# Opening degree-sum units of row blocks 4 to 7 moved to accumulating DMAs, per-block step tables re-timed, and the last rows' final work redistributed

A Trainium2 kernel in raw Bass, reviewed for correctness before it was run.

## The reference

~~~python
import numpy as np
import jax
import jax.numpy as jnp
def _softmax(x, axis=-1):
    return jax.nn.softmax(x, axis=axis)
def _gelu(x):
    return jax.nn.gelu(x, approximate=True)
def _silu(x):
    return jax.nn.silu(x)
def _sigmoid(x):
    return jax.nn.sigmoid(x)
def _layernorm(x, axis=-1, eps=1e-05):
    m = jnp.mean(x, axis=axis, keepdims=True)
    v = jnp.var(x, axis=axis, keepdims=True)
    return (x - m) / jnp.sqrt(v + eps)
def _scatter_add(tgt, idx, src, axis=0):
    return tgt.at[idx].add(src)
def _segment_sum(src, seg, n):
    return jax.ops.segment_sum(src, seg, n)
kernel_name = 'mk_adj_preln_d1_adj_r2_568cc6'
def setup_inputs(seed: int=0):
    np.random.seed(seed)
    _w = jnp.asarray
    def _rec_inputs():
        import jax
        import jax.numpy as jnp
        _gk = jax.random.key(seed)
        x = 7.22e-05 + 1 * jax.random.normal(jax.random.fold_in(_gk, 1), (4096, 256), jnp.float32)
        _a = jax.random.bernoulli(jax.random.fold_in(_gk, 2), 0.000488281, (4096, 4096))
        _a = jnp.logical_or(_a, jnp.eye(4096, dtype=bool))
        _af = _a.astype(jnp.float32)
        _af = _af * jax.random.uniform(jax.random.fold_in(_gk, 3), (4096, 4096), jnp.float32, 0.05, 1)
        adj = _af
        return (x, adj)
    x, adj = _rec_inputs()
    def _L0_gnn_setup():
        import jax, jax.numpy as jnp
        import numpy as np
        N = 8192
        F_IN = 256
        F_OUT = 256
        key = jax.random.key(seed)
        k = jax.random.split(key, 6)
        h = jax.random.normal(k[0], (N, F_IN), dtype=jnp.float32)
        adj = jax.random.uniform(k[1], (N, N), dtype=jnp.float32)
        W_neigh = jax.random.normal(k[2], (F_OUT, F_IN), dtype=jnp.float32) * (1.0 / np.sqrt(F_IN))
        b_neigh = jax.random.normal(k[3], (F_OUT,), dtype=jnp.float32) * 0.01
        W_self = jax.random.normal(k[4], (F_OUT, F_IN), dtype=jnp.float32) * (1.0 / np.sqrt(F_IN))
        b_self = jax.random.normal(k[5], (F_OUT,), dtype=jnp.float32) * 0.01
        return {'h': h, 'adj': adj, 'W_neigh': W_neigh, 'b_neigh': b_neigh, 'W_self': W_self, 'b_self': b_self}
    _L0_gnn_all = _L0_gnn_setup()
    _L0_gnn_in = {k: v for k, v in _L0_gnn_all.items() if k in ('W_neigh', 'b_neigh', 'W_self', 'b_self')}
    del _L0_gnn_all
    return {'x': x, 'adj': adj, 'L0_gnn_W_neigh': _L0_gnn_in['W_neigh'], 'L0_gnn_b_neigh': _L0_gnn_in['b_neigh'], 'L0_gnn_W_self': _L0_gnn_in['W_self'], 'L0_gnn_b_self': _L0_gnn_in['b_self']}
def reference(x, adj, L0_gnn_W_neigh, L0_gnn_b_neigh, L0_gnn_W_self, L0_gnn_b_self):
    import jax
    import jax.numpy as jnp
    def _L0_gnn_ref(h, adj, W_neigh, b_neigh, W_self, b_self):
        import jax, jax.numpy as jnp
        import numpy as np
        N = 8192
        F_IN = 256
        F_OUT = 256
        deg = jnp.sum(adj, axis=1, keepdims=True) + 1e-05
        adj_norm = adj / deg
        h_neigh = adj_norm @ h
        out = h_neigh @ W_neigh.T + b_neigh + h @ W_self.T + b_self
        return jax.nn.relu(out)
    h = jnp.maximum(_layernorm(x, axis=-1), 0.0)
    x = x + _L0_gnn_ref(h, adj, L0_gnn_W_neigh, L0_gnn_b_neigh, L0_gnn_W_self, L0_gnn_b_self)
    return x
_drawn_inputs = setup_inputs
def setup_inputs(seed=0):
    import zlib
    import numpy as np
    out = dict(_drawn_inputs(seed))
    spreads = {}
    factors = {'L0_gnn_b_neigh': 8.0, 'L0_gnn_b_self': 8.0}
    for name, (base, spread) in spreads.items():
        noise = np.random.default_rng([zlib.crc32(name.encode()), seed]).standard_normal(out[name].shape)
        drawn = base * np.exp(spread * noise) if base else spread * noise
        out[name] = jnp.asarray(drawn.astype(out[name].dtype))
    for name, factor in factors.items():
        out[name] = (out[name] * factor).astype(out[name].dtype)
    return out
~~~

## The kernel before

This version passed the check below.

~~~python
from contextlib import ExitStack
import concourse.bass as bass
from concourse import mybir
P = 128
ALU = mybir.AluOpType
ACT = mybir.ActivationFunctionType
AX = mybir.AxisListType
F32 = mybir.dt.float32
F32R = mybir.dt.float32r
LN_EPS = 1e-5
DEG_EPS = 1e-5
RAW = 6
RING = 4
UJ = 2
UI = 4
WARM = 9
def gnn_layer(nc, x, adj, wn, ws, bn, bs, out):
    _, T, F = x.shape
    Q, U, _, _, _ = adj.shape
    KC = F // P
    R = UI * P
    S = Q * U
    assert U * UJ == T and Q * UI == T and F == 2 * P and Q % 2 == 0 and Q == 8 and U == 16
    order = [(s % 2, s // 2) for s in range(2 * U - 4)] + [(q, u) for q in range(2) for u in range(U - 2, U)]
    order += [(s // U, s % U) for s in range(2 * U, S)]
    last_unit = [max(s for s in range(S) if order[s][0] == q) for q in range(Q)]
    PAIRS = T // 2
    by_dma = [(0, 0), (0, 1), (0, 3), (0, 5), (0, 7), (1, 0), (0, 9), (0, 11)] + [(1, u) for u in (1, 2, 4, 6, 8, 10)]
    dma_from = [5, 8, 11, 15, 18, 20, 22, 25, 27, 29, 31, 34, 37, 40]
    by_vector = [order[s] not in by_dma for s in range(S)]
    vector_added = [sum(by_vector[:s + 1]) for s in range(S)]
    first_added = [min(s for s in range(S) if order[s][0] == q and by_vector[s]) for q in range(Q)]
    own_at = [40, 57, 67, 77, 87, 97, 107, 123]
    weigh_at = [42, 59, 69, 79, 89, 99, 114, 130]
    square_at = [30, 49] + [o - 10 for o in own_at[2:]]
    moves = [2, 3] + [2] * (Q - 2)
    degrees_at = [w + 1 for w in weigh_at[:-1]]
    product_at = [31, 46, 61, 71] + [last_unit[q] + 3 for q in range(4, Q)]
    fold_at = [30, 33] + [last_unit[q] + 1 for q in range(2, Q - 1)]
    halves_at = [(32, 35), (48, 49)]
    flip_at = [37, 50, 55, 66] + [last_unit[q] + 2 for q in range(4, Q - 1)]
    runs_at = [38, 51, 64, 73] + [last_unit[q] + 4 for q in range(4, Q - 1)]
    norm_at = [0, 0, 1, 2] + [2 * p - 5 for p in range(4, PAIRS)]
    make_at = [0, 2, 3] + [2 * p - 2 for p in range(3, PAIRS - 1)] + [2 * PAIRS - 5]
    split_at = [0, 2, 3] + [2 * p - 1 for p in range(3, PAIRS - 1)] + [2 * PAIRS - 4]
    with ExitStack() as ctx:
        def sb(name, shape, dt=F32):
            return ctx.enter_context(nc.sbuf_tensor(name, shape, dt))
        def sem(name):
            return ctx.enter_context(nc.semaphore(name))
        x_sb = sb("x_sb", [P, T, F])
        h_hi = sb("h_hi", [P, T, F], F32R)
        h_lo = sb("h_lo", [P, T, F], F32R)
        adj_raw = sb("adj_raw", [P, RAW, UJ, R])
        adj_hi = sb("adj_hi", [P, RING, UJ, R], F32R)
        adj_lo = sb("adj_lo", [P, RING, UJ, R], F32R)
        shared = sb("shared", [P, 4, UI * F])
        h_row = shared[:, 0, :].rearrange("p (r a f) -> p r a f", r=2, a=2)
        own = shared[:, 1, :].rearrange("p (t f) -> p t f", t=UI)
        total_dma = shared[:, 2:4, :].rearrange("p q (a r) -> p q a r", a=UJ)
        w_hi = sb("w_hi", [P, KC, 2, F], F32R)
        w_lo = sb("w_lo", [P, KC, 2, F], F32R)
        p_hi = sb("p_hi", [P, KC, R], F32R)
        p_lo = sb("p_lo", [P, KC, R], F32R)
        ht = sb("ht", [P, 2, UI, KC, P], F32R)
        total = sb("total", [P, 2, UJ, R])
        sums = sb("sums", [P, 2, R])
        fold = sb("fold", [P, P])
        in_quarter = sb("in_quarter", [P, UI, 4])
        part = sb("part", [P, R // 32])
        picked = sb("picked", [P, UI, 4])
        b_sum = sb("b_sum", [P, 1, F])
        stats = sb("stats", [P, T, 6])
        mv = sb("mv", [P, T, 2])
        rstd = sb("rstd", [P, T])
        shift = sb("shift", [P, T])
        consts = sb("consts", [P, 3, 2])
        deg = sb("deg", [P, 3, UI])
        w_raw = own[:, :, :].rearrange("p (k w) f -> p k w f", w=2)
        b_raw = sums[:, 0, :].rearrange("p (b f) -> p b f", b=2)
        banks = ctx.enter_context(nc.psum_tensor("banks", [P, 8, 512], F32))
        s_x = [sem(f"x_pair_loaded{n}") for n in range(PAIRS)]
        s_x1 = sem("x_second_tile_loaded")
        s_w = sem("w_loaded")
        s_b = sem("b_loaded")
        s_raw = [sem(f"adj_raw_loaded{r}") for r in range(RAW)]
        s_h0 = sem("first_tiles_of_h_ready")
        s_warm = sem("warm_zeroed")
        s_var = sem("first_tiles_variances")
        s_first = sem("first_tiles_offsets")
        s_fold = sem("fold_step_done")
        s_quarter = sem("in_quarter_ready")
        s_flipped = sem("sums_flipped")
        s_part = sem("part_sums_ready")
        s_consts = sem("consts_ready")
        s_whi = sem("w_hi_ready")
        s_wlo = sem("w_lo_ready")
        s_bsum = sem("b_sum_ready")
        s_stats = sem("stats_done")
        s_mv = sem("mv_done")
        s_rstd = sem("rstd_step_done")
        s_minus = sem("minus_means_ready")
        s_norm = sem("norm_ready")
        s_h = sem("h_pair_ready")
        s_hhi = sem("h_hi_ready")
        s_hlo = sem("h_lo_ready")
        s_hi = sem("adj_hi_ready")
        s_lo = sem("adj_lo_ready")
        s_add = sem("unit_added")
        s_dadd = [sem(f"unit_added_by_dma{q}") for q in range(2)]
        s_used = sem("adj_unit_used")
        s_half = sem("first_feature_half_complete")
        s_phi = sem("p_hi_ready")
        s_plo = sem("p_lo_ready")
        s_square = sem("h_squares_turned")
        s_ht = sem("h_turned")
        s_own = sem("own_product_done")
        s_owned = sem("own_product_taken")
        s_ownb = sem("own_with_bias")
        s_folded = sem("total_folded")
        s_both = sem("dma_half_joined")
        s_sums = sem("degree_sums_joined")
        s_summed = sem("degrees_summed")
        s_deg = sem("degree_step_done")
        s_rdeg = sem("rdeg_ready")
        s_weighed = sem("weighed")
        s_joined = sem("rows_joined")
        s_relu = sem("relu_ready")
        s_final = sem("rows_final")
        s_last = sem("last_rows_joined")
        s_tail = [sem(f"last_rows_final{b}") for b in range(UI)]
        s_out = sem("out_stored")
        MAIN = [[0, 1], [2, 3]]
        SMALL = [4, 5]
        SUMMED = 7
        TAIL = [4, 5, 0, 1]
        block = ctx.enter_context(nc.Block())
        @block.sync
        def _(sp):
            def load_x(p):
                sp.dma_start(x_sb[:, 2 * p:2 * p + 2, :], x[:, 2 * p:2 * p + 2, :]).then_inc(s_x[p], 16)
            def load_unit(s):
                q, u = order[s]
                if s >= RAW:
                    old = s - RAW
                    if old == 0:
                        sp.wait_ge(s_used, 1)
                    else:
                        sp.wait_ge(s_hi, old)
                        sp.wait_ge(s_lo, old)
                    if by_vector[old]:
                        sp.wait_ge(s_add, vector_added[old])
                sp.dma_start(adj_raw[:, s % RAW, :, :], adj[q, u, :, :, :]).then_inc(s_raw[s % RAW], 16)
            def store_rows(q):
                rows = slice(q * UI, (q + 1) * UI)
                sp.wait_ge(s_final, q + 1)
                sp.dma_start(out[:, rows, :], x_sb[:, rows, :]).then_inc(s_out, 16)
            sp.dma_start(x_sb[:, 0, :], x[:, 0, :]).then_inc(s_x[0], 16)
            for s in range(S):
                load_unit(s)
                if s in (2, 3, 4):
                    load_x(s)
                if s >= 7 and s % 2 == 1 and (s + 3) // 2 < PAIRS:
                    load_x((s + 3) // 2)
                if s == 9:
                    sp.dma_start(w_raw[:, :, 0, :], wn).then_inc(s_w, 16)
                if s == 11:
                    sp.dma_start(w_raw[:, :, 1, :], ws).then_inc(s_w, 16)
                if s == 13:
                    sp.dma_start(b_raw[:, 0, :], bn.broadcast_to([P, F])).then_inc(s_b, 16)
                    sp.dma_start(b_raw[:, 1, :], bs.broadcast_to([P, F])).then_inc(s_b, 16)
                for q in range(Q - 1):
                    if s == weigh_at[q] + 12:
                        store_rows(q)
            for b in (3, 0, 1):
                row = slice((Q - 1) * UI + b, (Q - 1) * UI + b + 1)
                sp.wait_ge(s_tail[b], 1)
                sp.dma_start(out[:, row, :], x_sb[:, row, :]).then_inc(s_out, 16)
            sp.wait_ge(s_out, 16 * (Q - 1 + UI))
        @block.gpsimd
        def _(pool):
            def norm(p):
                cols = slice(2 * p, 2 * p + 2)
                pool.wait_ge(s_mv, p + 2)
                nc.gpsimd.tensor_tensor(rstd[:, cols], mv[:, cols, 1], consts[:, 0, :], ALU.add).then_inc(s_rstd, 1)
                pool.wait_ge(s_rstd, 2 * p)
                nc.gpsimd.tensor_tensor(rstd[:, cols], rstd[:, cols], consts[:, 1, :], ALU.pow).then_inc(s_rstd, 1)
                nc.gpsimd.tensor_tensor(shift[:, cols], mv[:, cols, 0], consts[:, 2, :], ALU.mult).then_inc(s_minus, 1)
                pool.wait_ge(s_rstd, 2 * p + 1)
                pool.wait_ge(s_minus, p - 1)
                nc.gpsimd.tensor_tensor(shift[:, cols], shift[:, cols], rstd[:, cols], ALU.mult).then_inc(s_norm, 1)
            def add_unit(n):
                q, u = by_dma[n]
                prior = sum(by_dma[m][0] == q for m in range(n))
                pool.wait_ge(s_used, dma_from[n])
                if prior >= 1:
                    pool.wait_ge(s_dadd[q], 16 * prior)
                    pool.dma_start(total_dma[:, q, :, :], adj[q, u, :, :, :], accum_op=ALU.add).then_inc(s_dadd[q], 16)
                else:
                    pool.dma_start(total_dma[:, q, :, :], adj[q, u, :, :, :]).then_inc(s_dadd[q], 16)
            def make_fold(part):
                if part == 0:
                    nc.gpsimd.memset(fold[:, :], 0.0).then_inc(s_fold, 1)
                for n in range(4 * part, 4 + 3 * part):
                    pool.wait_ge(s_fold, n + 1)
                    nc.gpsimd.affine_select(out=fold[:, :], in_=fold[:, :], compare_op=ALU.not_equal, fill=1.0,
                                            base=32 * n - 96, pattern=[[-1, P]], channel_multiplier=1).then_inc(s_fold, 1)
            def add_bias(q):
                pool.wait_ge(s_owned, q + 1)
                if q == 0:
                    pool.wait_ge(s_bsum, 1)
                nc.gpsimd.tensor_tensor(own[:, :, :], own[:, :, :], b_sum[:, :, :].broadcast_to([P, UI, F]), ALU.add) \
                  .then_inc(s_ownb, 1)
            def add_x(q):
                rows = slice(q * UI, (q + 1) * UI)
                pool.wait_ge(s_relu, q + 1)
                nc.gpsimd.tensor_tensor(x_sb[:, rows, :], x_sb[:, rows, :], own[:, :, :], ALU.add).then_inc(s_final, 1)
            for n, value in enumerate((LN_EPS, -0.5, -1.0)):
                nc.gpsimd.memset(consts[:, n, :], value).then_inc(s_consts, 1)
            make_fold(0)
            pool.wait_ge(s_consts, 3)
            for n, cols in enumerate((slice(0, 1), slice(1, 2), slice(2, 4))):
                pool.wait_ge(s_var, n + 1)
                nc.gpsimd.tensor_tensor(rstd[:, cols], rstd[:, cols], consts[:, 1, 0:cols.stop - cols.start], ALU.pow) \
                  .then_inc(s_rstd, 1)
                if n == 0:
                    make_fold(1)
            for s in range(S):
                for p in range(2, PAIRS):
                    if s == norm_at[p]:
                        norm(p)
                for n in range(len(by_dma)):
                    if s == dma_from[n] + 3:
                        add_unit(n)
                for q in range(Q):
                    if s == own_at[q] + 5 and q < Q - 1:
                        add_bias(q)
                    if s == weigh_at[q] + 7 and q < Q - 1:
                        add_x(q)
            add_bias(Q - 1)
            for t in range(2):
                row = (Q - 1) * UI + t
                pool.wait_ge(s_relu, Q + t)
                nc.gpsimd.tensor_tensor(x_sb[:, row, :], x_sb[:, row, :], own[:, t, :], ALU.add).then_inc(s_tail[t], 1)
        @block.scalar
        def _(act):
            def split_unit(s):
                act.wait_ge(s_raw[s % RAW], 16 * (s // RAW + 1))
                if s >= RING:
                    act.wait_ge(s_used, s - RING + 1)
                nc.scalar.activation(adj_hi[:, s % RING, :, :], adj_raw[:, s % RAW, :, :], ACT.Copy).then_inc(s_hi, 1)
            def normalise(t, slot):
                return nc.scalar.activation(slot, x_sb[:, t, :], ACT.Relu, bias=shift[:, t:t + 1], scale=rstd[:, t:t + 1])
            def make_h(p):
                if p == 1:
                    act.wait_ge(s_first, 3)
                else:
                    act.wait_ge(s_norm, p - 1)
                    act.wait_ge(s_hlo, p - 1)
                    if p == 2:
                        act.wait_ge(s_used, 1)
                normalise(2 * p, h_row[:, p % 2, 0, :])
                normalise(2 * p + 1, h_row[:, p % 2, 1, :]).then_inc(s_h, 1)
            def make_first_h():
                for a in range(2):
                    act.wait_ge(s_first, a + 1)
                    normalise(a, h_row[:, 0, a, :]).then_inc(s_h0, 1)
            def split_h(p):
                act.wait_ge(*((s_h0, 2) if p == 0 else (s_h, p)))
                nc.scalar.activation(h_hi[:, 2 * p:2 * p + 2, :], h_row[:, p % 2, :, :], ACT.Copy).then_inc(s_hhi, 1)
            def move_squares(q, n):
                act.wait_ge(s_square, 4 * q + 4)
                if q >= 1:
                    act.wait_ge(s_own, 2 * q)
                low = 1 if q == 0 else 3
                rows = slice(32 * (n // 4), 32 * (n // 4) + 32)
                feats = slice(32 * (n % 4), 32 * (n % 4) + 32)
                nc.scalar.activation(ht[feats, :, :, :, rows].rearrange("p l t k r -> p l (t k) r"),
                                     shared[rows, 0:low + 1:low, :].rearrange("p l (n f) -> p l n f", f=P)[:, :, :, feats],
                                     ACT.Copy).then_inc(s_ht, 1)
            def take_own(q):
                act.wait_ge(s_own, 2 * q + 2)
                if q >= 1:
                    act.wait_ge(s_final, q)
                nc.scalar.activation(own[:, 0:2, :], banks[:, SMALL[0], :].rearrange("p (t f) -> p t f", t=2), ACT.Copy)
                nc.scalar.activation(own[:, 2:4, :], banks[:, SMALL[1], :].rearrange("p (t f) -> p t f", t=2), ACT.Copy) \
                  .then_inc(s_owned, 1)
            def product_high(q):
                if q >= 1:
                    act.wait_ge(s_weighed, 2 * q)
                for k in range(KC):
                    if k == 0:
                        act.wait_ge(s_half, q + 1)
                    else:
                        act.wait_ge(s_used, last_unit[q] + 1)
                    nc.scalar.activation(p_hi[:, k, :], banks[:, MAIN[q % 2][k], :], ACT.Copy).then_inc(s_phi, 1)
            def relu(q):
                act.wait_ge(s_joined, q + 1)
                nc.scalar.activation(own[:, :, :], own[:, :, :], ACT.Relu).then_inc(s_relu, 1)
            act.wait_ge(s_consts, 1)
            nc.scalar.dma_start(x_sb[:, 1, :], x[:, 1, :]).then_inc(s_x1, 16)
            nc.scalar.dma_start(x_sb[:, 2:4, :], x[:, 2:4, :]).then_inc(s_x[1], 16)
            make_first_h()
            split_h(0)
            for s in range(1, S):
                split_unit(s)
                for p in range(1, PAIRS):
                    if s == make_at[p]:
                        make_h(p)
                    if s == split_at[p]:
                        split_h(p)
                if s == 28:
                    act.wait_ge(s_w, 32)
                    nc.scalar.activation(w_hi[:, :, :, :], w_raw[:, :, :, :], ACT.Copy).then_inc(s_whi, 1)
                for q in range(Q):
                    for n in range(16):
                        if s == square_at[q] + 2 + n // moves[q]:
                            move_squares(q, n)
                    if s == own_at[q] + 4:
                        take_own(q)
                    if s == product_at[q]:
                        product_high(q)
                    if s == weigh_at[q] + 6:
                        relu(q)
            product_high(Q - 1)
            for t in range(2):
                act.wait_ge(s_last, t + 1)
                nc.scalar.activation(own[:, t, :], own[:, t, :], ACT.Relu).then_inc(s_relu, 1)
            act.wait_ge(s_tail[2], 1)
            row = slice((Q - 1) * UI + 2, (Q - 1) * UI + 3)
            nc.scalar.dma_start(out[:, row, :], x_sb[:, row, :]).then_inc(s_out, 16)
        @block.vector
        def _(dve):
            def statistics(tiles, need):
                for t in tiles:
                    last = nc.vector.bn_stats(stats[:, t, :], x_sb[:, t, :])
                last.then_inc(s_stats, 1)
                dve.wait_ge(s_stats, need)
                for t in tiles:
                    last = nc.vector.bn_aggr(mv[:, t, :], stats[:, t, :])
                last.then_inc(s_mv, 1)
            def pair_statistics(p):
                dve.wait_ge(s_x[p], 16)
                statistics((2 * p, 2 * p + 1), p + 2)
            def first_variances(cols, n):
                dve.wait_ge(s_mv, n)
                nc.vector.tensor_scalar(rstd[:, cols], mv[:, cols, 1], LN_EPS, None, ALU.add).then_inc(s_var, 1)
            def first_offsets(cols, n):
                dve.wait_ge(s_rstd, n)
                nc.vector.scalar_tensor_tensor(out=shift[:, cols], in0=mv[:, cols, 0], scalar=-1.0, in1=rstd[:, cols],
                                               op0=ALU.mult, op1=ALU.mult).then_inc(s_first, 1)
            def split_h(p):
                dve.wait_ge(s_hhi, p + 1)
                nc.vector.tensor_tensor(h_lo[:, 2 * p:2 * p + 2, :], h_row[:, p % 2, :, :],
                                        h_hi[:, 2 * p:2 * p + 2, :].bitcast(F32), ALU.subtract).then_inc(s_hlo, 1)
            def split_unit(s):
                r = s % RING
                dve.wait_ge(s_hi, s)
                if s >= RING:
                    dve.wait_ge(s_used, s - RING + 1)
                nc.vector.tensor_tensor(adj_lo[:, r, :, :], adj_raw[:, s % RAW, :, :], adj_hi[:, r, :, :].bitcast(F32),
                                        ALU.subtract).then_inc(s_lo, 1)
            def add_unit(s):
                q, u = order[s]
                if s == first_added[q]:
                    if q >= 2:
                        dve.wait_ge(s_folded, q - 1)
                    nc.vector.tensor_copy(total[:, q % 2, :, :], adj_raw[:, s % RAW, :, :]).then_inc(s_add, 1)
                else:
                    dve.wait_ge(s_add, vector_added[s] - 1)
                    nc.vector.tensor_tensor(total[:, q % 2, :, :], total[:, q % 2, :, :], adj_raw[:, s % RAW, :, :],
                                            ALU.add).then_inc(s_add, 1)
            def fold_sums(q):
                dve.wait_ge(s_add, vector_added[last_unit[q]])
                if q == 0:
                    dve.wait_ge(s_bsum, 1)
                if q >= 2:
                    dve.wait_ge(s_flipped, q - 1)
                nc.vector.tensor_tensor(sums[:, q % 2, :], total[:, q % 2, 0, :], total[:, q % 2, 1, :], ALU.add) \
                  .then_inc(s_folded, 1)
            def join_half(q, a):
                dve.wait_ge(s_dadd[q], 16 * sum(b == q for b, _ in by_dma))
                if a == 0:
                    dve.wait_ge(s_folded, q + 1)
                else:
                    dve.wait_ge(s_both, 2 * q + 1)
                nc.vector.tensor_tensor(sums[:, q % 2, :], sums[:, q % 2, :], total_dma[:, q, a, :], ALU.add) \
                  .then_inc(s_both, 1)
            def flip_sums(q):
                if q < 2:
                    dve.wait_ge(s_both, 2 * q + 2)
                else:
                    dve.wait_ge(s_folded, q + 1)
                if q >= 1:
                    dve.wait_ge(s_part, q)
                nc.vector.transpose(total_dma[:, 0, 0, :], sums[:, q % 2, :]).then_inc(s_flipped, 1)
            def sum_runs(q):
                dve.wait_ge(s_flipped, q + 1)
                if q >= 1:
                    dve.wait_ge(s_summed, q)
                nc.vector.tensor_reduce(part[:, :], total_dma[:, 0, 0, :].rearrange("p (c s) -> p c s", s=32), AX.X, ALU.add) \
                  .then_inc(s_part, 1)
            def turn_squares(q, part):
                if part == 0:
                    if q == 0:
                        dve.wait_ge(s_hhi, PAIRS)
                        dve.wait_ge(s_hlo, PAIRS)
                    else:
                        dve.wait_ge(s_ht, 16 * q)
                elif q == 0:
                    dve.wait_ge(s_wlo, 1)
                elif q == 1:
                    dve.wait_ge(s_both, 4)
                source = (h_hi, h_lo)[part]
                place = 0 if part == 0 else 1 if q == 0 else 3
                for n in range(2):
                    tiles = slice(q * UI + 2 * n, q * UI + 2 * n + 2)
                    nc.vector.transpose(shared[:, place, n * 2 * F:(n + 1) * 2 * F],
                                        source[:, tiles, :].bitcast(F32).rearrange("p t f -> p (t f)")).then_inc(s_square, 1)
            def product_low(q):
                for k in range(KC):
                    dve.wait_ge(s_phi, 2 * q + k + 1)
                    nc.vector.tensor_tensor(p_lo[:, k, :], banks[:, MAIN[q % 2][k], :], p_hi[:, k, :].bitcast(F32),
                                            ALU.subtract).then_inc(s_plo, 1)
            def degrees(q):
                dve.wait_ge(s_summed, q + 1)
                if q == 0:
                    dve.wait_ge(s_quarter, 5)
                nc.vector.tensor_tensor(picked[:, :, :], banks[:, SUMMED, 0:R // 32].rearrange("p (t n) -> p t n", n=4),
                                        in_quarter[:, :, :], ALU.mult).then_inc(s_deg, 1)
                dve.wait_ge(s_deg, 3 * q + 1)
                nc.vector.tensor_reduce(deg[:, 2, :], picked[:, :, :], AX.X, ALU.add).then_inc(s_deg, 1)
                dve.wait_ge(s_deg, 3 * q + 2)
                nc.vector.tensor_scalar(deg[:, 0, :], deg[:, 2, :], DEG_EPS, None, ALU.add).then_inc(s_deg, 1)
                dve.wait_ge(s_deg, 3 * q + 3)
                nc.vector.reciprocal(deg[:, 1, :], deg[:, 0, :]).then_inc(s_rdeg, 1)
            def join_rows(q):
                dve.wait_ge(s_weighed, 2 * q + 2)
                dve.wait_ge(s_ownb, q + 1)
                dve.wait_ge(s_rdeg, q + 1)
                for t in range(UI):
                    last = nc.vector.scalar_tensor_tensor(
                        out=own[:, t, :], in0=banks[:, SMALL[t // 2], (t % 2) * F:(t % 2 + 1) * F],
                        scalar=deg[:, 1, t:t + 1], in1=own[:, t, :], op0=ALU.mult, op1=ALU.add)
                last.then_inc(s_joined, 1)
            nc.vector.memset(p_hi[:, 0, :].bitcast(F32), 0.0).then_inc(s_warm, 1)
            nc.vector.memset(in_quarter[:, :, :], 0.0).then_inc(s_quarter, 1)
            dve.wait_ge(s_quarter, 1)
            for n in range(4):
                nc.vector.memset(in_quarter[32 * n:32 * n + 32, :, n], 1.0).then_inc(s_quarter, 1)
            dve.wait_ge(s_x[0], 16)
            statistics((0,), 1)
            first_variances(slice(0, 1), 1)
            dve.wait_ge(s_x1, 16)
            statistics((1,), 2)
            first_variances(slice(1, 2), 2)
            first_offsets(slice(0, 1), 1)
            first_offsets(slice(1, 2), 2)
            pair_statistics(1)
            first_variances(slice(2, 4), 3)
            split_h(0)
            first_offsets(slice(2, 4), 3)
            split_unit(1)
            pair_statistics(2)
            split_unit(2)
            split_h(1)
            pair_statistics(3)
            for s in range(3, S):
                if s < T and (s % 2 == 0 and s < T - 2 or s == T - 3):
                    split_h(order[s][1])
                split_unit(s)
                for p in range(4, PAIRS):
                    if s == norm_at[p]:
                        pair_statistics(p)
                if by_vector[s]:
                    add_unit(s)
                if s == 29:
                    dve.wait_ge(s_whi, 1)
                    nc.vector.tensor_tensor(w_lo[:, :, :, :], w_raw[:, :, :, :], w_hi[:, :, :, :].bitcast(F32),
                                            ALU.subtract).then_inc(s_wlo, 1)
                    dve.wait_ge(s_b, 32)
                    nc.vector.tensor_tensor(b_sum[:, 0, :], b_raw[:, 0, :], b_raw[:, 1, :], ALU.add).then_inc(s_bsum, 1)
                for q in range(Q):
                    if s == square_at[q]:
                        turn_squares(q, 0)
                    if s == square_at[q] + 1:
                        turn_squares(q, 1)
                    if s == product_at[q]:
                        product_low(q)
                for q in range(Q - 1):
                    if s == fold_at[q]:
                        fold_sums(q)
                    for a in range(2):
                        if q < 2 and s == halves_at[q][a]:
                            join_half(q, a)
                    if s == flip_at[q]:
                        flip_sums(q)
                    if s == runs_at[q]:
                        sum_runs(q)
                for q in range(Q):
                    if s == weigh_at[q] + 4:
                        degrees(q)
                    if s == weigh_at[q] + 5:
                        join_rows(q)
            fold_sums(Q - 1)
            flip_sums(Q - 1)
            sum_runs(Q - 1)
            degrees(Q - 1)
            product_low(Q - 1)
            dve.wait_ge(s_ownb, Q)
            dve.wait_ge(s_rdeg, Q)
            for t in range(UI):
                dve.wait_ge(s_weighed, 2 * (Q - 1) + t + 1)
                nc.vector.scalar_tensor_tensor(out=own[:, t, :], in0=banks[:, TAIL[t], 0:F], scalar=deg[:, 1, t:t + 1],
                                               in1=own[:, t, :], op0=ALU.mult, op1=ALU.add).then_inc(s_last, 1)
            for t in range(2, UI):
                row = (Q - 1) * UI + t
                dve.wait_ge(s_last, t + 1)
                nc.vector.scalar_tensor_tensor(out=x_sb[:, row, :], in0=own[:, t, :], scalar=0.0, in1=x_sb[:, row, :],
                                               op0=ALU.max, op1=ALU.add).then_inc(s_tail[t], 1)
        @block.tensor
        def _(pe):
            def first_unit():
                for a in range(UJ):
                    pe.wait_ge(s_raw[0], 16)
                    pe.wait_ge(s_h0, a + 1)
                    for k in range(KC):
                        done = nc.tensor.matmul(banks[:, MAIN[0][k], :], h_row[:, 0, a, k * P:(k + 1) * P],
                                                adj_raw[:, 0, a, :], start=(a == 0), stop=False)
                done.then_inc(s_used, 1)
            def add_unit(s):
                q, u = order[s]
                r = s % RING
                if u == 0 and q >= 2:
                    pe.wait_ge(s_plo, 2 * (q - 1))
                for stage, (m, part) in enumerate(((h_hi, adj_hi), (h_lo, adj_hi), (h_hi, adj_lo))):
                    if stage == 0:
                        pe.wait_ge(s_hi, s)
                        if s < T:
                            pe.wait_ge(s_hhi, u + 1)
                    elif stage == 1:
                        if s < T:
                            pe.wait_ge(s_hlo, u + 1)
                    else:
                        pe.wait_ge(s_lo, s)
                    for k in range(KC):
                        for a in range(UJ):
                            j = UJ * u + a
                            done = nc.tensor.matmul(banks[:, MAIN[q % 2][k], :], m[:, j, k * P:(k + 1) * P], part[:, r, a, :],
                                                    start=(j == 0 and stage == 0), stop=False)
                done.then_inc(s_used, 1)
            def close_block(s):
                q, u = order[s]
                r = s % RING
                if s < T:
                    pe.wait_ge(s_hlo, u + 1)
                pe.wait_ge(s_lo, s)
                for k in range(KC):
                    bank = banks[:, MAIN[q % 2][k], :]
                    feats = slice(k * P, (k + 1) * P)
                    for a in range(UJ):
                        j = UJ * u + a
                        nc.tensor.matmul(bank, h_hi[:, j, feats], adj_hi[:, r, a, :], start=False, stop=False)
                        nc.tensor.matmul(bank, h_lo[:, j, feats], adj_hi[:, r, a, :], start=False, stop=False)
                        done = nc.tensor.matmul(bank, h_hi[:, j, feats], adj_lo[:, r, a, :], start=False, stop=(a == UJ - 1))
                    if k == 0:
                        done.then_inc(s_half, 1)
                done.then_inc(s_used, 1)
            def close_last(k):
                bank = banks[:, MAIN[(Q - 1) % 2][k], :]
                feats = slice(k * P, (k + 1) * P)
                for s in (S - 2, S - 1):
                    pe.wait_ge(s_lo, s)
                    for a in range(UJ):
                        j = UJ * order[s][1] + a
                        last = s == S - 1 and a == UJ - 1
                        nc.tensor.matmul(bank, h_hi[:, j, feats], adj_hi[:, s % RING, a, :], start=False, stop=False)
                        nc.tensor.matmul(bank, h_lo[:, j, feats], adj_hi[:, s % RING, a, :], start=False, stop=False)
                        done = nc.tensor.matmul(bank, h_hi[:, j, feats], adj_lo[:, s % RING, a, :], start=False, stop=last)
                if k == 0:
                    done.then_inc(s_half, 1)
                else:
                    done.then_inc(s_used, 2)
            def own_product(q):
                pe.wait_ge(s_ht, 16 * q + 16)
                if q == 0:
                    pe.wait_ge(s_wlo, 1)
                else:
                    pe.wait_ge(s_joined, q)
                for t in range(UI):
                    for k in range(KC):
                        for n, (part, w) in enumerate(((0, w_hi), (0, w_lo), (1, w_hi))):
                            last = nc.tensor.matmul(banks[:, SMALL[t // 2], (t % 2) * F:(t % 2 + 1) * F], ht[:, part, t, k, :],
                                                    w[:, k, 1, :], start=(k == 0 and n == 0), stop=(k == KC - 1 and n == 2))
                    if t % 2 == 1:
                        last.then_inc(s_own, 1)
            def sum_degrees(q):
                pe.wait_ge(s_part, q + 1)
                if q == 0:
                    pe.wait_ge(s_fold, 8)
                else:
                    pe.wait_ge(s_deg, 3 * q)
                nc.tensor.matmul(banks[:, SUMMED, 0:R // 32], fold[:, :], part[:, :], start=True, stop=True) \
                  .then_inc(s_summed, 1)
            def weigh(q):
                pe.wait_ge(s_plo, 2 * q + 2)
                pe.wait_ge(s_owned, q + 1)
                for t in range(UI):
                    cols = slice(t * P, (t + 1) * P)
                    for k in range(KC):
                        for n, (m, w) in enumerate(((p_hi, w_hi), (p_hi, w_lo), (p_lo, w_hi))):
                            last = nc.tensor.matmul(banks[:, SMALL[t // 2], (t % 2) * F:(t % 2 + 1) * F], m[:, k, cols],
                                                    w[:, k, 0, :], start=(k == 0 and n == 0), stop=(k == KC - 1 and n == 2))
                    if t % 2 == 1:
                        last.then_inc(s_weighed, 1)
            def weigh_last():
                pe.wait_ge(s_owned, Q)
                for k in range(KC):
                    pe.wait_ge(s_plo, 2 * (Q - 1) + k + 1)
                    for t in range(UI):
                        cols = slice(t * P, (t + 1) * P)
                        for n, (m, w) in enumerate(((p_hi, w_hi), (p_hi, w_lo), (p_lo, w_hi))):
                            last = nc.tensor.matmul(banks[:, TAIL[t], 0:F], m[:, k, cols], w[:, k, 0, :],
                                                    start=(k == 0 and n == 0), stop=(k == KC - 1 and n == 2))
                        if k == KC - 1:
                            last.then_inc(s_weighed, 1)
            pe.wait_ge(s_warm, 1)
            for _ in range(WARM):
                nc.tensor.matmul(banks[:, SMALL[0], :], p_hi[:, 0, 0:P], p_hi[:, 0, :], start=True, stop=True)
            first_unit()
            for s in range(1, S - 2):
                if s in last_unit:
                    close_block(s)
                else:
                    add_unit(s)
                for q in range(Q):
                    if s == own_at[q]:
                        own_product(q)
                    if s == weigh_at[q]:
                        weigh(q)
                    if q < Q - 1 and s == degrees_at[q]:
                        sum_degrees(q)
            close_last(0)
            sum_degrees(Q - 1)
            close_last(1)
            weigh_last()
def kernel(x, adj, L0_gnn_W_neigh, L0_gnn_b_neigh, L0_gnn_W_self, L0_gnn_b_self):
    import numpy as np
    import concourse.bacc as bacc
    from concourse.bass_utils import run_bass_kernel_spmd
    x, adj, wn, bn, ws, bs = (np.asarray(a) for a in (
        x, adj, L0_gnn_W_neigh, L0_gnn_b_neigh, L0_gnn_W_self, L0_gnn_b_self))
    N, F = x.shape
    T, Q, U = N // P, N // (UI * P), N // (UJ * P)
    def turned_weights(w):
        return w.T.reshape(F // P, P, F).transpose(1, 0, 2)
    arrays = {
        "x_in": x.reshape(T, P, F).transpose(1, 0, 2),
        "adj_in": adj.reshape(Q, UI * P, U, UJ, P).transpose(0, 2, 4, 3, 1),
        "w_neigh": turned_weights(wn),
        "w_self": turned_weights(ws),
        "b_neigh": bn.reshape(1, F),
        "b_self": bs.reshape(1, F),
    }
    arrays = {name: np.ascontiguousarray(a) for name, a in arrays.items()}
    nc = bacc.Bacc("TRN2", target_bir_lowering=False, num_devices=1)
    args = [nc.dram_tensor(name, a.shape, mybir.dt.from_np(a.dtype), kind="ExternalInput").ap()
            for name, a in arrays.items()]
    args.append(nc.dram_tensor("rows_out", (P, T, F), F32, kind="ExternalOutput").ap())
    gnn_layer(nc, *args)
    result = run_bass_kernel_spmd(nc, [arrays], core_ids=[0])
    rows = result.results[0]["rows_out"]
    return np.ascontiguousarray(rows.transpose(1, 0, 2)).reshape(N, F)
~~~

## The change

The change takes work off the vector engine. For row blocks 4 to 7, the first four adjacency units of the degree sum are now added into `total` by GpSimd DMAs: a plain copy, then three accumulating ones, issued while the previous block is multiplied. The vector engine joins at the fifth unit. The step tables for own products, weighing, squares, products and runs are moved to suit the freed time, and `take_own` runs one step earlier. At the end, only row tile 0 goes through ScalarE and GpSimd, and the vector engine finishes tiles 1 to 3.

~~~diff
--- before.py
+++ after.py
@@ -26,21 +26,23 @@
     last_unit = [max(s for s in range(S) if order[s][0] == q) for q in range(Q)]
     PAIRS = T // 2
     by_dma = [(0, 0), (0, 1), (0, 3), (0, 5), (0, 7), (1, 0), (0, 9), (0, 11)] + [(1, u) for u in (1, 2, 4, 6, 8, 10)]
     dma_from = [5, 8, 11, 15, 18, 20, 22, 25, 27, 29, 31, 34, 37, 40]
-    by_vector = [order[s] not in by_dma for s in range(S)]
+    pre = {q: [(q, u) for u in range(4)] for q in range(4, Q)}
+    pre_from = [(16 * (q - 1) + d, q, n) for q in pre for n, d in enumerate((2, 6, 10, 13))]
+    by_vector = [order[s] not in by_dma and order[s] not in pre.get(order[s][0], []) for s in range(S)]
     vector_added = [sum(by_vector[:s + 1]) for s in range(S)]
     first_added = [min(s for s in range(S) if order[s][0] == q and by_vector[s]) for q in range(Q)]
-    own_at = [40, 57, 67, 77, 87, 97, 107, 123]
-    weigh_at = [42, 59, 69, 79, 89, 99, 114, 130]
-    square_at = [30, 49] + [o - 10 for o in own_at[2:]]
+    own_at = [40, 56, 68, 79, 89, 98, 108, 123]
+    weigh_at = [44, 60, 72, 83, 93, 102, 114, 130]
+    square_at = [30, 48] + [o - 10 for o in own_at[2:]]
     moves = [2, 3] + [2] * (Q - 2)
     degrees_at = [w + 1 for w in weigh_at[:-1]]
-    product_at = [31, 46, 61, 71] + [last_unit[q] + 3 for q in range(4, Q)]
+    product_at = [31, 46, 62, 74, 85] + [last_unit[q] + 3 for q in range(5, Q)]
     fold_at = [30, 33] + [last_unit[q] + 1 for q in range(2, Q - 1)]
     halves_at = [(32, 35), (48, 49)]
     flip_at = [37, 50, 55, 66] + [last_unit[q] + 2 for q in range(4, Q - 1)]
-    runs_at = [38, 51, 64, 73] + [last_unit[q] + 4 for q in range(4, Q - 1)]
+    runs_at = [38, 51, 65, 77, 88] + [last_unit[q] + 4 for q in range(5, Q - 1)]
     norm_at = [0, 0, 1, 2] + [2 * p - 5 for p in range(4, PAIRS)]
     make_at = [0, 2, 3] + [2 * p - 2 for p in range(3, PAIRS - 1)] + [2 * PAIRS - 5]
     split_at = [0, 2, 3] + [2 * p - 1 for p in range(3, PAIRS - 1)] + [2 * PAIRS - 4]
     with ExitStack() as ctx:
@@ -107,8 +109,9 @@
         s_hi = sem("adj_hi_ready")
         s_lo = sem("adj_lo_ready")
         s_add = sem("unit_added")
         s_dadd = [sem(f"unit_added_by_dma{q}") for q in range(2)]
+        s_pre = [sem(f"first_units_added_by_dma{b}") for b in range(2)]
         s_used = sem("adj_unit_used")
         s_half = sem("first_feature_half_complete")
         s_phi = sem("p_hi_ready")
         s_plo = sem("p_lo_ready")
@@ -171,9 +174,9 @@
                     sp.dma_start(b_raw[:, 1, :], bs.broadcast_to([P, F])).then_inc(s_b, 16)
                 for q in range(Q - 1):
                     if s == weigh_at[q] + 12:
                         store_rows(q)
-            for b in (3, 0, 1):
+            for b in (0, 1, 3):
                 row = slice((Q - 1) * UI + b, (Q - 1) * UI + b + 1)
                 sp.wait_ge(s_tail[b], 1)
                 sp.dma_start(out[:, row, :], x_sb[:, row, :]).then_inc(s_out, 16)
             sp.wait_ge(s_out, 16 * (Q - 1 + UI))
@@ -197,8 +200,16 @@
                     pool.wait_ge(s_dadd[q], 16 * prior)
                     pool.dma_start(total_dma[:, q, :, :], adj[q, u, :, :, :], accum_op=ALU.add).then_inc(s_dadd[q], 16)
                 else:
                     pool.dma_start(total_dma[:, q, :, :], adj[q, u, :, :, :]).then_inc(s_dadd[q], 16)
+            def add_ahead(at, q, n):
+                pool.wait_ge(s_used, at)
+                if n == 0:
+                    pool.wait_ge(s_folded, q - 1)
+                    pool.dma_start(total[:, q % 2, :, :], adj[q, n, :, :, :]).then_inc(s_pre[q % 2], 16)
+                else:
+                    pool.wait_ge(s_pre[q % 2], 64 * (q // 2 - 2) + 16 * n)
+                    pool.dma_start(total[:, q % 2, :, :], adj[q, n, :, :, :], accum_op=ALU.add).then_inc(s_pre[q % 2], 16)
             def make_fold(part):
                 if part == 0:
                     nc.gpsimd.memset(fold[:, :], 0.0).then_inc(s_fold, 1)
                 for n in range(4 * part, 4 + 3 * part):
@@ -231,18 +242,20 @@
                         norm(p)
                 for n in range(len(by_dma)):
                     if s == dma_from[n] + 3:
                         add_unit(n)
+                for at, q, n in pre_from:
+                    if s == at + 2:
+                        add_ahead(at, q, n)
                 for q in range(Q):
                     if s == own_at[q] + 5 and q < Q - 1:
                         add_bias(q)
                     if s == weigh_at[q] + 7 and q < Q - 1:
                         add_x(q)
             add_bias(Q - 1)
-            for t in range(2):
-                row = (Q - 1) * UI + t
-                pool.wait_ge(s_relu, Q + t)
-                nc.gpsimd.tensor_tensor(x_sb[:, row, :], x_sb[:, row, :], own[:, t, :], ALU.add).then_inc(s_tail[t], 1)
+            row = (Q - 1) * UI
+            pool.wait_ge(s_relu, Q)
+            nc.gpsimd.tensor_tensor(x_sb[:, row, :], x_sb[:, row, :], own[:, 0, :], ALU.add).then_inc(s_tail[0], 1)
         @block.scalar
         def _(act):
             def split_unit(s):
                 act.wait_ge(s_raw[s % RAW], 16 * (s // RAW + 1))
@@ -315,18 +328,17 @@
                 for q in range(Q):
                     for n in range(16):
                         if s == square_at[q] + 2 + n // moves[q]:
                             move_squares(q, n)
-                    if s == own_at[q] + 4:
+                    if s == min(own_at[q] + 3, S - 1):
                         take_own(q)
                     if s == product_at[q]:
                         product_high(q)
                     if s == weigh_at[q] + 6:
                         relu(q)
             product_high(Q - 1)
-            for t in range(2):
-                act.wait_ge(s_last, t + 1)
-                nc.scalar.activation(own[:, t, :], own[:, t, :], ACT.Relu).then_inc(s_relu, 1)
+            act.wait_ge(s_last, 1)
+            nc.scalar.activation(own[:, 0, :], own[:, 0, :], ACT.Relu).then_inc(s_relu, 1)
             act.wait_ge(s_tail[2], 1)
             row = slice((Q - 1) * UI + 2, (Q - 1) * UI + 3)
             nc.scalar.dma_start(out[:, row, :], x_sb[:, row, :]).then_inc(s_out, 16)
         @block.vector
@@ -361,9 +373,13 @@
                 nc.vector.tensor_tensor(adj_lo[:, r, :, :], adj_raw[:, s % RAW, :, :], adj_hi[:, r, :, :].bitcast(F32),
                                         ALU.subtract).then_inc(s_lo, 1)
             def add_unit(s):
                 q, u = order[s]
-                if s == first_added[q]:
+                if s == first_added[q] and q in pre:
+                    dve.wait_ge(s_pre[q % 2], 64 * (q // 2 - 1))
+                    nc.vector.tensor_tensor(total[:, q % 2, :, :], total[:, q % 2, :, :], adj_raw[:, s % RAW, :, :],
+                                            ALU.add).then_inc(s_add, 1)
+                elif s == first_added[q]:
                     if q >= 2:
                         dve.wait_ge(s_folded, q - 1)
                     nc.vector.tensor_copy(total[:, q % 2, :, :], adj_raw[:, s % RAW, :, :]).then_inc(s_add, 1)
                 else:
@@ -512,9 +528,9 @@
             for t in range(UI):
                 dve.wait_ge(s_weighed, 2 * (Q - 1) + t + 1)
                 nc.vector.scalar_tensor_tensor(out=own[:, t, :], in0=banks[:, TAIL[t], 0:F], scalar=deg[:, 1, t:t + 1],
                                                in1=own[:, t, :], op0=ALU.mult, op1=ALU.add).then_inc(s_last, 1)
-            for t in range(2, UI):
+            for t in range(1, UI):
                 row = (Q - 1) * UI + t
                 dve.wait_ge(s_last, t + 1)
                 nc.vector.scalar_tensor_tensor(out=x_sb[:, row, :], in0=own[:, t, :], scalar=0.0, in1=x_sb[:, row, :],
                                                op0=ALU.max, op1=ALU.add).then_inc(s_tail[t], 1)
~~~

## The check

The check is the build for the chip, then a run in the instruction-level simulator with its race detector on. The run must end, and the outputs must be finite and agree with the reference within bounds. The ways it can end:

A. it passes
B. a data race: two accesses to the same memory (SBUF, PSUM or DRAM) that nothing orders, a PSUM bank conflict among them
C. a semaphore race: a wait that different increments can meet, or an increment or clear that is not ordered with a wait and can change what the wait sees
D. deadlock or hang: instructions wait on each other for ever, whether the build finds the cycle, the simulator stops, or the run times out
E. NaN or inf turns up in an output or on the way
F. wrong values: finite, but they differ from the reference by more than the check allows
G. a read of memory that was never written or still holds another tile's data, or an access out of bounds
H. the build refuses the kernel: no space, an operand or instruction that the hardware rules do not allow, or a check of the builder such as low-precision accumulation
I. the chip stops the program with an error

## The review, before the run

**Accumulating DMAs into `total`.** The first DMA for block q waits `pool.wait_ge(s_folded, q - 1)`, so `fold_sums(q-2)` has read the same half. Later ones wait `64 * (q // 2 - 2) + 16 * n`. That is 16, 32, 48 for q=4 and 5, and 80, 96, 112 for q=6 and 7. Totals are 64 and 128, matching the vector wait `64 * (q // 2 - 1)`. The second round of increments on each semaphore is ordered behind the first round's vector wait through `s_folded`. Safe.

**Counts in `s_add`.** `by_vector` excludes the pre units, so `first_added[q]` is 16q+4 for q≥4. The new branch increments `s_add` once, and SP only waits on it when `by_vector[old]`. Consistent.

**Shapes.** `adj[q, n]` and `total[:, q % 2]` are both [128, 2, 512] fp32. Safe.

**Tail.** `s_relu` gets seven increments in the loop and one after, meeting `wait_ge(s_relu, Q)`. Each `s_tail` entry has one producer: GpSimd for tile 0, VectorE for tiles 1 to 3. Safe.

**PE against the moved tables.**
- `weigh` at 44, 60, 72, 83, 93, 102, 114 follows `product_low` at 31, 46, 62, 74, 85, 98, 114. Safe.
- `take_own` at 43, 59, 71, 82, 92, 101, 111, 126 follows `own_product` three steps earlier. Safe.
- `sum_runs` at 65, 77, 88 follows the previous `sum_degrees` at PE steps 61, 73, 84. Safe.

**Order inside one vector step.** This place deserves the least trust, because the tables share a loop whose order within a step is fixed. `square_at[1]` moves from 49 to 48, so `turn_squares(1, 1)`, issued at `s == square_at[q] + 1`, moves from step 50 to step 49.

That call waits `elif q == 1: dve.wait_ge(s_both, 4)`, because it overwrites `shared[:, 3]`, which is `total_dma[:, 1]`. The wait protects the data that `join_half(1, ...)` still has to read.

`s_both` rises only in `join_half`. The table is unchanged: `halves_at = [(32, 35), (48, 49)]`. The increments come at steps 32, 35, 48 and 49, and the fourth is `join_half(1, 1)` at step 49.

Within a step, the first `for q in range(Q)` loop issues `turn_squares` and `product_low`. The following `for q in range(Q - 1)` loop issues `fold_sums`, `join_half`, `flip_sums` and `sum_runs`. At step 49 the vector stream is therefore:
1. `split_unit(49)` and `add_unit(49)`
2. `turn_squares(1, 1)`: wait for `s_both >= 4`, with the count at 3
3. `join_half(1, 1)`: the only instruction that makes it 4

Both are on the vector engine. The Trainium skill (PSUM — Partial Sum Buffer) states that VectorE's queue is strict FIFO, so the third item cannot pass the second. No other engine touches `s_both`. In the old version the wait stood at step 50, after all four increments.

**What follows.**
- PE can use unit 49, but unit 50 needs `s_lo` at 50, which never comes.
- ScalarE stops at step 50 in `move_squares(1, 0)`, which waits for `s_square >= 8` with the count at 6.
- GpSimd stops in `add_x(0)` at step 51. It needs `relu(0)`, which needs `join_rows(0)`, which stands later in vector step 49.
- SP runs out of free raw slots.

Every stream waits for ever. The new DMAs are never issued, since GpSimd is stuck before its step 52.

**Anything earlier.** Before vector step 49 the moved early items are `weigh(0)`, `sum_degrees(0)` and `degrees(0)`, two steps later, and `take_own(0)` and `turn_squares(1, 0)`, one step earlier, all still behind their waits. `turn_squares(1, 0)` at 48 waits `s_ht >= 16`, met at ScalarE step 39. No race or illegal operand shows up first.

Chances: A 2%, B 1%, C 1%, D 94%, E 0.3%, F 0.7%, G 0.3%, H 0.5%, I 0.2%.

Forecast: D.

## The result

The version deadlocked.

~~~text
DeadlockException: Deadlock detected!
simulate(): machine quiescent with 44 timeline(s) still parked — deadlock:
  core 0 I-1124: parked on SemWait { wait: SyncWait { sync_type: semaphore, id: 168, ant_name: Some("rows_joined"), wait_mode: sem_ge_imm, wait_value: Some(1), wait_reg: None }, receive_overhead_ns: 8 }
  core 0 I-1126: parked on DeviceAcquire { device: Engine { engine: Activation, component: WAIT_STAGE }, role: OTHER, parts: DeviceParts { mask: 65535, mode: 0 } }
  core 0 I-2184: parked on SemWait { wait: SyncWait { sync_type: semaphore, id: 162, ant_name: Some("dma_half_joined"), wait_mode: sem_ge_imm, wait_value: Some(4), wait_reg: None }, receive_overhead_ns: 7 }
  core 0 I-2185: parked on DeviceAcquire { device: Engine { engine: DVE, component: WAIT_STAGE }, role: OTHER, parts: DeviceParts { mask: 65535, mode: 0 } }
  core 0 I-2187: parked on DeviceAcquire { device: Engine { engine: DVE, component: WAIT_STAGE }, role: OTHER, parts: DeviceParts { mask: 65535, mode: 0 } }
  core 0 I-264: parked on SemWait { wait: SyncWait { sync_type: semaphore, id: 146, ant_name: Some("adj_lo_ready"), wait_mode: sem_ge_imm, wait_value: Some(50), wait_reg: None }, receive_overhead_ns: 0 }
  core 0 I-3609: parked on DeviceAcquire { device: Engine { engine: PE, component: WAIT_STAGE }, role: OTHER, parts: DeviceParts { mask: 65535, mode: 0 } }
  core 0 I-3609: parked on SemWait { wait: SyncWait { sync_type: semaphore, id: 146, ant_name: Some("adj_lo_ready"), wait_mode: sem_ge_imm, wait_value: Some(50), wait_reg: None }, receive_overhead_ns: 29 }
  core 0 I-3610: parked on DeviceAcquire { device: Engine { engine: PE, component: WAIT_STAGE }, role: OTHER, parts: DeviceParts { mask: 65535, mode: 0 } }
  core 0 I-3611: parked on DeviceAcquire { device: Engine { engine: PE, component: WAIT_STAGE }, role: OTHER, parts: DeviceParts { mask: 65535, mode: 0 } }
  core 0 I-3612: parked on DeviceAcquire { device: Engine { engine: PE, component: WAIT_STAGE }, role: OTHER, parts: DeviceParts { mask: 65535, mode: 0 } }
  core 0 I-3614: parked on DeviceAcquire { device: Engine { engine: PE, component: WAIT_STAGE }, role: OTHER, parts: DeviceParts { mask: 65535, mode: 0 } }
  core 0 I-3615: parked on DeviceAcquire { device: Engine { engine: PE, component: WAIT_STAGE }, role: OTHER, parts: DeviceParts { mask: 65535, mode: 0 } }
  core 0 I-3616: parked on DeviceAcquire { device: Engine { engine: PE, component: WAIT_STAGE }, role: OTHER, parts: DeviceParts { mask: 65535, mode: 0 } }
[cut]
~~~

## The repair

A later version passed the same check. Against the failing version:

~~~diff
--- before.py
+++ after.py
@@ -39,9 +39,9 @@
     degrees_at = [w + 1 for w in weigh_at[:-1]]
     product_at = [31, 46, 62, 74, 85] + [last_unit[q] + 3 for q in range(5, Q)]
     fold_at = [30, 33] + [last_unit[q] + 1 for q in range(2, Q - 1)]
-    halves_at = [(32, 35), (48, 49)]
-    flip_at = [37, 50, 55, 66] + [last_unit[q] + 2 for q in range(4, Q - 1)]
-    runs_at = [38, 51, 65, 77, 88] + [last_unit[q] + 4 for q in range(5, Q - 1)]
+    halves_at = [(32, 35), (47, 48)]
+    flip_at = [37, 51, 55, 66] + [last_unit[q] + 2 for q in range(4, Q - 1)]
+    runs_at = [38, 52, 65, 77, 88] + [last_unit[q] + 4 for q in range(5, Q - 1)]
     norm_at = [0, 0, 1, 2] + [2 * p - 5 for p in range(4, PAIRS)]
     make_at = [0, 2, 3] + [2 * p - 2 for p in range(3, PAIRS - 1)] + [2 * PAIRS - 5]
     split_at = [0, 2, 3] + [2 * p - 1 for p in range(3, PAIRS - 1)] + [2 * PAIRS - 4]
~~~

## Why

**The fault.** `square_at[1]` went from 49 to 48. The call `turn_squares(q, 1)` is issued at `if s == square_at[q] + 1:`, so for q = 1 it moved from vector step 50 to step 49. Its first act is `dve.wait_ge(s_both, 4)`. The table that produces the fourth increment, `halves_at = [(32, 35), (48, 49)]`, did not move.

**Order in code.** Only `join_half` increments `s_both`, at vector steps 32, 35, 48 and 49. Each vector step, after its splits and adds, runs the `for q in range(Q)` loop with `turn_squares` and `product_low`. It then runs the `for q in range(Q - 1)` loop with `join_half`. So at step 49 the waiter, `turn_squares(1, 1)`, stands before the holder, `join_half(1, 1)`, on the same engine. The count is 3. The waiter needs 4, and the holder cannot issue until the waiter leaves. In the passing version the wait stood one step after all four increments.

**Reading the message.**
- The parked wait is "dma_half_joined" with value 4. Two calls wait for that value, `turn_squares(1, 1)` and `flip_sums(1)`. The second stands in step 50 after `split_unit(50)`, which would have raised `s_lo` to 50. PE is parked on "adj_lo_ready" with value 50, so step 50 was not reached and the wait is the one in `turn_squares`.
- The PE wait is the third stage of `add_unit(50)`. The other wait for the same value fits SP in `load_unit(56)`, where `old` is 50.
- "rows_joined" with value 1 is `relu(0)` on ScalarE, at step `weigh_at[0] + 6` = 50. Its source, `join_rows(0)`, is in the last loop of vector step 49, behind the stuck wait.
- The listing is cut and shows no GpSimd line. By the code GpSimd stops in `add_x(0)` at step 51, which waits for `relu(0)`.

**The repair.** `halves_at = [(32, 35), (47, 48)]` removes the fault. The fourth increment now comes in vector step 48, before `turn_squares(1, 1)` in step 49. The earlier join is covered: `fold_sums(1)` runs at step 33, and the last of the seven DMAs into `total_dma[:, 1]` is issued at GpSimd step 43, with `join_half` still waiting on `s_dadd[1]`.

This is a cure, not a silencing. The wait stays. `turn_squares(1, 1)` writes `shared[:, 3]`, which is `total_dma[:, 1]`, and `join_half(1, 1)` reads the second half of it. Dropping the wait in the failing version would let the squares overwrite sums not yet joined (not run).

The moves of `flip_at[1]` from 50 to 51 and `runs_at[1]` from 51 to 52 are not needed to break the cycle by the code: with the halves at 47 and 48, the waits of both calls are met at the old steps too. The halves line alone was not run.

The accumulating DMAs into `total`, `s_pre`, the earlier `take_own` and the reworked tail play no part. The repair leaves them unchanged and passes. The first `add_ahead` stands at GpSimd step 52, beyond the stop.

## On a chip

It would hang on a chip as well: the Trainium skill (PSUM — Partial Sum Buffer) says VectorE's queue is strict FIFO, so `join_half(1, 1)` could not pass the wait that depends on it, and no other engine increments `s_both`. The Trainium skill (Debugging Trainium Hangs) lists an unsatisfiable set of semaphore waits as a cause of kernel hangs; no chip run is shown.

## The review in hindsight

The review was right in letter and cause. The deciding step was to turn the moved `square_at[1]` into a step number for `turn_squares(1, 1)`, list the four steps at which `s_both` rises, and then read the order of the two loops inside vector step 49.

One consequence was wrong: "ScalarE stops at step 50 in `move_squares(1, 0)`". The ScalarE loop runs over q with all of q's calls together, so at step 50 it reaches `relu(0)` under q = 0 before `move_squares(1, 0)` under q = 1. `relu(0)` waits for `join_rows(0)`, which the review itself placed later in vector step 49, and the message shows "rows_joined" with value 1. Applying to ScalarE the same reading of order within a step that was applied to VectorE would have given the right stop. The forecast did not depend on it.

## What to carry to other kernels

When step tables that place calls in an engine's stream are re-timed, list for each wait the step of every increment it counts, and compare against the new step even where the producing table was not edited. When producer and consumer fall in the same step on one engine, the order of the calls inside the step decides, and a wait that cannot be met without an increment standing later in the same engine's stream never ends. Repair such a case by moving the producer earlier or the consumer later, and check the moved call's own waits and the waits on its increments in the same way; keep the wait where it guards memory that is used again.
